# A change to a kernel

A Trainium2 kernel in raw Bass. Each change is traced through the code before it is run; then its result is given, and at the end why.

## The inputs

From the reference program:

~~~python
kernel_name = 'mk_adaln_attn_ffn_d1_seqx_r4_3b4c06'
~~~

The reference program's inputs, by name, type and shape:

~~~text
x: float32 [32, 64, 1024]
itok_B_0_2: int32 [32]
itok_B_0_7: int32 [32]
L0_cond_W: float32 [1024, 1024]
L0_cond_lora_A: float32 [5, 1024, 32]
L0_cond_lora_B_w: float32 [1024, 32]
L0_attn_w_qkv: float32 [1536, 1024]
L0_attn_b_qkv: float32 [1536]
L0_attn_w_o: float32 [1024, 1024]
L0_attn_b_o: float32 [1024]
L0_cond2_W: float32 [1024, 1024]
L0_cond2_Wr: float32 [8, 1024]
L0_cond2_A: float32 [8, 16, 1024]
L0_cond2_B: float32 [8, 1024, 16]
L0_ffn_W_base: float32 [1024, 1024]
L0_ffn_b_base: float32 [1024]
L0_ffn_W_router: float32 [8, 1024]
L0_ffn_A: float32 [8, 16, 1024]
L0_ffn_B: float32 [8, 1024, 16]
~~~

## The kernel

This version passes the check below. Parts that the changes do not touch are left out, as marked.

~~~python
import numpy as np
import concourse.bass as bass
from concourse import mybir
from collections import namedtuple
from contextlib import ExitStack
F32 = mybir.dt.float32
F32R = mybir.dt.float32r
BF16 = mybir.dt.bfloat16
I32 = mybir.dt.int32
ALU = mybir.AluOpType
ACT = mybir.ActivationFunctionType
AX = mybir.AxisListType
P = 128
BATCH, SEQ, D = 32, 64, 1024
TOK = BATCH * SEQ
UNITS = TOK // P
BPU = P // SEQ
KT = D // P
HEADS, KVH, HD = 32, 8, 32
GRP = HEADS // KVH
QUADS = KVH // 4
QKV = (HEADS + 2 * KVH) * HD
QK = (HEADS + KVH) * HD
BANK = 512
NCH = QKV // BANK
LAB, LR = 5, 32
EXP, ER = 8, 16
ERS = EXP * ER
GATED = EXP + ERS
FOUT = D + GATED
FCOLS = FOUT + GATED
FCH = 256
SCALE = float(HD) ** -0.5
LORA_SCALE = 0.5
MOE_SCALE = 2.0
LANG_BIAS = 5.0
HALF = KT // 2
def need(engine, semaphore, value):
    if isinstance(value, int) and value <= 0:
        return
    engine.wait_ge(semaphore, value)
Programs = namedtuple("Programs", "sync scalar gpsimd vector tensor")
def build(nc, a):
    with ExitStack() as ctx:
        names = {}
        def sem(name):
            if name not in names:
                names[name] = ctx.enter_context(nc.semaphore(name))
# ... lines 49 to 65 stand in the diff
        with nc.Block() as block:
            @block.sync
            def _(sp):
                for stage in (folding1, attend, folding2, forward):
                    stage.sync(sp)
            @block.scalar
            def _(act):
                for stage in (folding1, attend, folding2, forward):
                    stage.scalar(act)
            @block.gpsimd
            def _(pool):
# ... lines 77 to 79 left out
            def _(dve):
# ... lines 81 to 83 left out
            def _(pe):
                for stage in (folding1, attend, folding2, forward):
                    stage.tensor(pe)
def halves(c, b):
    flat = c[:, b, :, :].rearrange("p k c -> p (k c)")
    return flat[:, 0:D], flat[:, D:2 * D]
def by_tile(flat):
    return flat.rearrange("p (k t) -> p k t", k=KT)
class Fold:
    TILES = KT + 1
# ... lines 94 to 96 left out
    def __init__(self, sem, tag, psum, ring, c_h, c_l, odd, w_dram, c_dram, lb_dram, last_width,
                 w_raw, w_h, w_l, lb_h, lb_l, out_h, out_l, lora_h, lora_l):
        self.psum, self.ring, self.c_h, self.c_l, self.odd = psum, ring, c_h, c_l, odd
        self.w_dram, self.c_dram, self.lb_dram, self.last_width = w_dram, c_dram, lb_dram, last_width
        self.w_raw, self.w_h, self.w_l, self.lb_h, self.lb_l = w_raw, w_h, w_l, lb_h, lb_l
        self.out_h, self.out_l, self.lora_h, self.lora_l = out_h, out_l, lora_h, lora_l
        self.chunks = c_dram.shape[0]
# ... lines 104 to 107 left out
        self.w_high, self.w_low = sem(f"{tag}_w_high"), sem(f"{tag}_w_low")
        self.chunk_loaded = [sem(f"{tag}_chunk_loaded{h}") for h in range(2)]
        self.chunk_high, self.chunk_low = sem(f"{tag}_chunk_high"), sem(f"{tag}_chunk_low")
        self.done = sem(f"{tag}_tile_done")
        self.out_high, self.out_low = sem(f"{tag}_out_high"), sem(f"{tag}_out_low")
    def later_chunks(self, engine, step):
# ... lines 114 to 118 left out
        for ch in range(2 * pairs + 1 if pairs > 1 else 1, self.chunks):
            last = ch == self.chunks - 1
# ... lines 121 to 131 left out
    def load_chunk(self, sp, ch, h):
        sp.dma_start(self.raw_chunk(h), self.c_dram[bass.ds(ch, 1), :, self.half(h), :].rearrange("o p k c -> (o p) k c")).then_inc(self.chunk_loaded[h], 16)
# ... lines 134 to 147 left out
    def high_w(self, act, k):
        act.wait_ge(self.w_loaded[k], 16)
        act.activation(self.w_h[:, k, :], self.w_raw[k], ACT.Copy).then_inc(self.w_high, 1)
    def high_lora(self, act):
        act.wait_ge(self.lb_loaded, 16)
        act.wait_ge(self.w_low, KT)
        for r in range(0, P, self.lr):
            last = act.activation(self.lb_h[:, :, r:r + self.lr], self.lb_raw, ACT.Copy)
        last.then_inc(self.lb_high, 1)
    def high_out(self, act, i, j, e, width, src):
        dst = self.out_h(i, j, e, width) if i < KT else self.lora_h(j, e, width)
# ... lines 159 to 165 left out
    def high_later(self, act, beside_last):
        def step(j, e, width, last):
            ch = 2 * j + e
            for i in range(self.TILES):
                act.wait_ge(self.done, ch * self.TILES + i + 1)
# ... lines 171 to 177 left out
    def low_half(self, dve, ch, e, h):
        dve.wait_ge(self.chunk_high, 2 * ch + h + 1)
        high = self.c_h[:, self.buffer(e), self.half(h), :]
        dve.tensor_tensor(self.c_l[:, self.buffer(e), self.half(h), :], self.raw_chunk(h), high.bitcast(F32), ALU.subtract).then_inc(self.chunk_low, 1)
# ... lines 182 to 184 left out
    def low_lora(self, dve):
        dve.wait_ge(self.lb_high, 1)
        for r in range(0, P, self.lr):
            rs = slice(r, r + self.lr)
            last = dve.tensor_tensor(self.lb_l[:, :, rs], self.lb_raw, self.lb_h[:, :, rs].bitcast(F32), ALU.subtract)
        last.then_inc(self.lb_low, 1)
    def low_out(self, dve, i, j, e, width, src):
        pairs = [(self.out_l(i, j, e, width), self.out_h(i, j, e, width), src)] if i < KT else self.lora_l(j, e, width, src)
        for lo, hi, part in pairs:
            last = dve.tensor_tensor(lo, part, hi.bitcast(F32), ALU.subtract)
        last.then_inc(self.out_low, 1)
# ... lines 196 to 199 left out
    def low_later(self, dve):
        def step(j, e, width, last):
            ch = 2 * j + e
            for i in range(self.TILES):
                dve.wait_ge(self.out_high, ch * self.TILES + i + 1)
# ... lines 205 to 208 left out
    def low_w(self, dve, k):
        dve.wait_ge(self.w_high, k + 1)
        dve.tensor_tensor(self.w_l[:, k, :], self.w_raw[k], self.w_h[:, k, :].bitcast(F32), ALU.subtract).then_inc(self.w_low, 1)
    def products(self, pe, out, i, k, e, width, start):
        cols = slice(i * P, (i + 1) * P)
# ... lines 214 to 217 left out
        mm = pe.matmul(out, sl, ch, start=False, stop=k == KT - 1, skip_group_check=True)
        if k == KT - 1:
            mm.then_inc(self.done, 1)
    def first(self, pe, k):
        pe.wait_ge(self.w_low, k + 1)
        if k % HALF == 0:
            pe.wait_ge(self.chunk_low, k // HALF + 1)
        for i in range(KT):
            self.products(pe, self.first_ps(i), i, k, 0, FCH, k == 0 and i < self.FIRST)
    def first_lora(self, pe):
        pe.wait_ge(self.lb_low, 1)
        for k in range(KT):
            self.products(pe, self.first_ps(KT), KT, k, 0, FCH, k == 0)
    def later(self, pe):
        def step(j, e, width, last):
            ch = 2 * j + e
            for g in range(0, self.TILES, self.GROUP):
                for k in range(KT):
                    if g == 0 and k % HALF == 0:
                        pe.wait_ge(self.chunk_low, 2 * ch + k // HALF + 1)
                    for i in range(g, g + self.GROUP):
                        if k == 0 and not (isinstance(ch, int) and ch == 1 and g == 0):
# ... lines 240 to 257 stand in the diff
        for r in (slice(LR, 2 * LR), slice(3 * LR, 4 * LR)):
# ... lines 259 to 266 stand in the diff
        for k in range(KT):
            if k < 2:
                fold.load_chunk(sp, 0, k)
            fold.load_w(sp, k)
        fold.load_lora(sp)
        def step(j, e, width, last):
            fold.load_next_chunk(sp, 2 * j + e)
        fold.later_chunks(sp, step)
# ... lines 275 to 294 left out
    def tensor(pe):
        for k in range(KT):
            fold.first(pe, k)
        fold.first_lora(pe)
        fold.later(pe)
    return Programs(sync, scalar, gpsimd, vector, tensor)
def load_unit(sp, sem, a, ring, u, half):
    cols = slice(half * HALF * P, (half + 1) * HALF * P)
    sp.dma_start(ring[:, 3, cols], a["x_t"][bass.ds(u, 1), :, half * HALF:(half + 1) * HALF, :]
                 .rearrange("o p k t -> (o p) (k t)")).then_inc(sem(f"x_in{half}"), 16)
# ... lines 305 to 315 stand in the diff
    b_bc = sb("b_bc", [P, QKV])
    NH = HEADS + KVH
    rot_t = sb("rot_t", [P, 2, NH, HD // 2])
    roped = sb("roped", [P, NH, HD // 2, 2])
    q_h, q_l = (sb(n, [P, BPU, QUADS * GRP, SEQ], F32R) for n in ("q_h", "q_l"))
    keys = sb("keys", [P, QUADS * P])
    k_h, k_l = (sb(n, [P, QUADS, BPU, 4, SEQ], F32R) for n in ("k_h", "k_l"))
    v_hl = sb("v_hl", [P, 2, QUADS, 2, 2, HD], F32R)
    vb_h, vb_l = (sb(n, [P, BPU, QUADS, 2, 4, HD], F32R) for n in ("vb_h", "vb_l"))
    prob = sb("prob", [P, BPU, 2, KVH, SEQ])
    smax, ssum, sinv = (sb(n, [P, BPU, 2, KVH]) for n in ("smax", "ssum", "sinv"))
    pt_h, pt_l = (sb(n, [P, QUADS, 2, 2, P], F32R) for n in ("pt_h", "pt_l"))
    attn = ring[:, 2, :].rearrange("p (k b t) -> p k b t", k=KT, b=BPU)
    cos, sin = sb("cos", [P, HD // 2]), sb("sin", [P, HD // 2])
    hmask = sb("hmask", [P, 4])
    ident = sb("ident", [P, P])
# ... lines 332 to 339 stand in the diff
    x_high, x_low, a_high, a_low = sem("x_high"), sem("x_low"), sem("a_high"), sem("a_low")
    half_done = sem("half_done")
    low_copied, low_t, low_high, low_ready = sem("low_copied"), sem("low_t"), sem("low_high"), sem("low_ready")
    qkv_done, qkv_out = sem("qkv_done"), sem("qkv_out")
    bank_out, low_done = sem("bank_out"), sem("low_done")
    rot_re, rot_im, rotated = sem("rot_re"), sem("rot_im"), sem("rotated")
# ... lines 346 to 349 left out
        sem(n) for n in ("s_done", "s_max", "s_sub", "s_exp", "s_sum", "s_inv", "s_norm"))
    pt_done, pt_high, pt_low = sem("pt_done"), sem("pt_high"), sem("pt_low")
    pv_done, pv_out, stored = sem("pv_done"), sem("pv_out"), sem("attn_stored")
# ... lines 353 to 362 left out
    TURNS = [(0, ["k0", "k1", 0, 1]), (1, [2, 3, 4, 5]), (0, [6, 7])]
# ... lines 364 to 373 left out
    def sync(sp):
        def load_x(u):
            for half in range(2):
                need(sp, x_low, 2 * u + half - 1)
                load_unit(sp, sem, a, ring, u, half)
        def load_a(u):
            need(sp, a_low, u)
            for b in range(BPU):
                lab = sp.value_load(index[0:1, bass.ds(u * BPU + b, 1)], min_val=0, max_val=LAB - 1)
                sp.dma_start(a_raw[:, b, :, :], a["lora_a"][bass.ds(lab, 1), :, :, :].rearrange("o p k r -> (o p) k r")).then_inc(a_in, 16)
        def step(u, main, score, value, nxt):
# ... lines 385 to 388 left out
            if score and not main:
                sp.wait_ge(half_done, 2 * UNITS)
                for k in range(KT):
                    fold2.load_w(sp, k)
                sp.wait_ge(x_low, 2 * UNITS)
                fold2.load_lora(sp)
                fold2.load_next_chunk(sp, 1)
            if value:
                sp.wait_ge(pv_out, 2 * w + 2)
                sp.dma_start(a["attn"][bass.ds(w, 1), :, :].rearrange("o p c -> (o p) c"),
                             attn[:, :, :, :].rearrange("p k b t -> p (k b t)")).then_inc(stored, 16)
        sp.wait_ge(fold1.lb_low, 1)
        for half in range(2):
            load_unit(sp, sem, a, ring, 0, half)
        sp.wait_ge(fold1.done, fold1.TILES * (fold1.chunks - 1))
        sp.dma_start(index[:, :], a["labeler"]).then_inc(index_in, 16)
        sp.wait_ge(index_in, 16)
        load_a(0)
        sp.wait_ge(fold1.done, fold1.TILES * fold1.chunks)
        for dst, src in consts:
            sp.dma_start(dst, src).then_inc(const_in, 16)
# ... lines 410 to 412 left out
        sp.wait_ge(stored, 16 * UNITS)
    def high_x(act, u, half):
        act.wait_ge(x_in[half], 16 * (u + 1))
        need(act, half_done, 2 * u + half - 1)
        act.activation(x_h[:, ks(half), :], x_raw[:, ks(half), :], ACT.Copy).then_inc(x_high, 1)
    def high_a(act, u):
        act.wait_ge(a_in, 32 * (u + 1))
        need(act, low_done, u)
        act.activation(a_h[:, :, :].rearrange("p k (b r) -> p b k r", b=BPU), a_raw[:, :, :, :], ACT.Copy).then_inc(a_high, 1)
# ... lines 422 to 425 left out
    def scalar(act):
        def queries(v, turn, at, n0, n1):
            return act.activation(q_h[:, :, n0:n1, :].rearrange("p b n t -> p n b t"), q_ps(turn, at, n1 - n0), ACT.Copy)
        def values_out(w, b):
# ... lines 430 to 432 left out
            act.activation(attn[:, :, b, :], s_ps[:, b, :].rearrange("p (k t) -> p k t", k=KT), ACT.Copy).then_inc(pv_out, 1)
        def probs_high(w, b):
            act.wait_ge(pt_done, 2 * w + b + 1)
            act.activation(pt_h[:, :, :, :, :].rearrange("p q j g t -> p q (j g t)"), t_ps[:, :, :], ACT.Copy).then_inc(pt_high, 1)
        def step(u, main, score, value, nxt):
            v, w = u - 1, u - 2
            if value:
                probs_high(w, 0)
            if score:
                act.wait_ge(qkv_out, v + 1)
# ... lines 443 to 453 stand in the diff
                        fold2.high_w(act, 0)
                    else:
                        fold2.high_chunk(act, 1, 1)
            if score:
                act.wait_ge(qk_t, 3 * v + 1)
                need(act, k_low, v)
                act.activation(keys[:, :], t_ps[:, 0, 0:QUADS * P], ACT.Copy).then_inc(k_out, 1)
# ... lines 461 to 464 left out
                for c in range(4):
                    last = act.activation(k_h[:, :, :, c, :].rearrange("p q b t -> p (q b) t"), k_tiles(), ACT.Copy, scale=hmask[:, c:c + 1])
                last.then_inc(k_high, 1)
# ... lines 468 to 474 left out
                for b in range(BPU):
                    for h in range(2):
                        last = act.activation(diag(vb_h, b, h), v_hl[b * SEQ:(b + 1) * SEQ, 0, :, :, h, :].bitcast(F32), ACT.Copy)
                last.then_inc(vb_high, 1)
                if not main:
                    fold2.high_w(act, 2)
                    fold2.high_w(act, 3)
            if nxt:
                high_x(act, u + 1, 0)
            if score:
                for b in range(BPU):
                    if not main:
                        fold2.high_w(act, 4 + b)
                    act.wait_ge(s_sub, 2 * v + b + 1)
# ... lines 489 to 505 stand in the diff
                fold2.high_chunk(act, 0, 0)
        act.wait_ge(const_in, 16 * len(consts))
        act.activation(mask_r[:, :], mask_f[:, 0:BANK], ACT.Copy)
        act.activation(mask_l[:, :], mask_f[:, BANK:BANK + P], ACT.Copy).then_inc(mask_ready, 1)
        steps(act, step)
    def gpsimd(pool):
        def split_x(u, half):
            pool.wait_ge(x_high, 2 * u + half + 1)
            pool.tensor_tensor(x_l[:, ks(half), :], x_raw[:, ks(half), :], x_h[:, ks(half), :].bitcast(F32), ALU.subtract).then_inc(x_low, 1)
        def split_a(u):
            pool.wait_ge(a_high, u + 1)
            pool.tensor_tensor(a_l[:, :, :].rearrange("p k (b r) -> p b k r", b=BPU), a_raw[:, :, :, :],
                               a_h[:, :, :].bitcast(F32).rearrange("p k (b r) -> p b k r", b=BPU), ALU.subtract).then_inc(a_low, 1)
        def normalise(v, b):
            pool.wait_ge(s_inv, 2 * v + b + 1)
            rows = prob[:, b, :, :, :].rearrange("p g c k -> p (g c) k")
            pool.tensor_tensor(rows, rows, sinv[:, b, :, :].rearrange("p g c -> p (g c)").unsqueeze(2).to_broadcast([P, 2 * KVH, SEQ]),
                               ALU.mult).then_inc(s_norm, 1)
        def step(u, main, score, value, nxt):
            v = u - 1
            if score:
                pool.wait_ge(rot_re, v + 1)
                pool.tensor_tensor(roped[:, :, :, 0], roped[:, :, :, 0], rot_t[:, 0, :, :], ALU.subtract).then_inc(rotated, 1)
                pool.wait_ge(rot_im, v + 1)
                pool.tensor_tensor(roped[:, :, :, 1], roped[:, :, :, 1], rot_t[:, 1, :, :], ALU.add).then_inc(rotated, 1)
# ... lines 531 to 542 left out
        pool.wait_ge(fold1.done, fold1.TILES * fold1.chunks)
# ... lines 544 to 546 left out
    def vector(dve):
        def rotate(v, part):
            pairs = qkv[:, 0:QK].rearrange("p (h i two) -> p h i two", i=HD // 2, two=2)
            for n, (dst, table) in enumerate(((roped[:, :, :, part], (cos, sin)[part]), (rot_t[:, part, :, :], (sin, cos)[part]))):
                last = dve.tensor_tensor(dst, pairs[:, :, :, n], table[:, :].unsqueeze(1).to_broadcast([P, NH, HD // 2]), ALU.mult)
            last.then_inc((rot_re, rot_im)[part], 1)
        def probs_low(w, b):
            dve.wait_ge(pt_high, 2 * w + b + 1)
            dve.tensor_tensor(pt_l[:, :, :, :, :].rearrange("p q j g t -> p q (j g t)"), t_ps[:, :, :],
                              pt_h[:, :, :, :, :].bitcast(F32).rearrange("p q j g t -> p q (j g t)"), ALU.subtract).then_inc(pt_low, 1)
        def queries(v, turn, at, n0, n1):
            dve.tensor_tensor(q_l[:, :, n0:n1, :].rearrange("p b n t -> p n b t"), q_ps(turn, at, n1 - n0),
                              q_h[:, :, n0:n1, :].bitcast(F32).rearrange("p b n t -> p n b t"), ALU.subtract).then_inc(qk_low, 1)
        def step(u, main, score, value, nxt):
            v, w = u - 1, u - 2
            if value:
                probs_low(w, 0)
            if score:
                dve.wait_ge(qkv_out, v + 1)
                dve.wait_ge(const_in, 16 * len(consts))
                need(dve, rotated, 2 * v)
                need(dve, qk_t, 3 * v)
                rotate(v, 0)
                rotate(v, 1)
# ... lines 571 to 583 stand in the diff
                queries(v, 0, 2, 0, 2)
                dve.wait_ge(qk_high, 3 * v + 2)
                queries(v, 1, 0, 2, 6)
                dve.wait_ge(k_high, v + 1)
                for c in range(4):
                    last = dve.scalar_tensor_tensor(k_l[:, :, :, c, :].rearrange("p q b t -> p (q b) t"), k_tiles(), hmask[:, c:c + 1],
                                                    k_h[:, :, :, c, :].bitcast(F32).rearrange("p q b t -> p (q b) t"), ALU.mult, ALU.subtract)
                last.then_inc(k_low, 1)
                if not main:
# ... lines 593 to 598 left out
                for b in range(BPU):
                    for h in range(2):
                        last = dve.tensor_copy(diag(vb_l, b, h), v_hl[b * SEQ:(b + 1) * SEQ, 1, :, :, h, :].bitcast(F32))
                last.then_inc(vb_low, 1)
# ... lines 603 to 610 left out
                def less_max(b):
# ... lines 612 to 614 left out
                    dve.tensor_tensor(flat(b), scores, row(smax, b).unsqueeze(2).to_broadcast([P, 2 * KVH, SEQ]), ALU.subtract).then_inc(s_sub, 1)
                def inverse_sum(b):
                    dve.wait_ge(s_exp, 2 * v + b + 1)
                    dve.tensor_reduce(row(ssum, b), flat(b), AX.X, ALU.add).then_inc(s_sum, 1)
                    dve.wait_ge(s_sum, 2 * v + b + 1)
                    dve.reciprocal(row(sinv, b), row(ssum, b)).then_inc(s_inv, 1)
                less_max(0)
                if not main:
                    fold2.low_w(dve, 4)
                inverse_sum(0)
# ... lines 625 to 637 stand in the diff
                need(dve, v_low, u)
# ... lines 639 to 653 stand in the diff
            if k == 0:
# ... lines 655 to 677 stand in the diff
        def transpose_qk(v, turns):
            if 0 in turns:
                pe.wait_ge(rotated, 2 * v + 2)
                need(pe, pt_low, 2 * v)
            flat = roped[:, :, :, :].rearrange("p h i two -> p (h i two)")
            for turn in turns:
                to, tiles = TURNS[turn]
                if turn == 2:
                    pe.wait_ge(qk_low, 3 * v + 1)
                for at, n in enumerate(tiles):
                    col = (QUADS * GRP + int(n[1]) if isinstance(n, str) else n) * P
                    mm = pe.transpose(t_ps[:, to, at * P:(at + 1) * P], flat[:, col:col + P], ident[:, :])
                mm.then_inc(qk_t, 1)
        def scores(v, b):
# ... lines 692 to 697 left out
            for g in range(2):
                pe.matmul(s_ps[:, g, :], mask_l[:, :], mask_r[:, :], start=True, stop=False)
                for q in range(QUADS):
                    o = s_ps[:, g, q * 4 * SEQ:(q + 1) * 4 * SEQ]
                    cols = slice(q * GRP + 2 * g, q * GRP + 2 * g + 2)
                    for n, (qq, kk) in enumerate(((q_h, k_h), (q_h, k_l), (q_l, k_h))):
                        mm = pe.matmul(o, qq[:, b, cols, :].rearrange("p g t -> p (g t)"), kk[:, q, b, :, :].rearrange("p c t -> p (c t)"),
                                       start=False, stop=q == QUADS - 1 and n == 2)
            mm.then_inc(s_done, 1)
        def transpose_p(v, b):
# ... lines 708 to 710 left out
            for q in range(QUADS):
                for j in range(2):
                    for g in range(2):
                        at = (j * 2 + g) * P
                        c = q * 4 + j * 2
                        mm = pe.transpose(t_ps[:, q, at:at + P], prob[:, b, g, c:c + 2, :].rearrange("p c k -> p (c k)"), ident[:, :])
            mm.then_inc(pt_done, 1)
        def attend(v, b):
# ... lines 719 to 724 left out
            for q in range(QUADS):
                for j in range(2):
                    for vv, pp in ((vb_h, pt_h), (vb_h, pt_l), (vb_l, pt_h)):
                        mm = pe.matmul(s_ps[:, b, q * 4 * SEQ:(q + 1) * 4 * SEQ], vv[:, b, q, j, :, :].rearrange("p c d -> p (c d)"),
                                       pp[:, q, j, :, :].rearrange("p g t -> p (g t)"), start=n % 6 == 0, stop=n % 6 == 5)
                        n += 1
            mm.then_inc(pv_done, 1)
        def transpose_down(u):
            if isinstance(u, int) and u == 0:
# ... lines 734 to 751 stand in the diff
                if main:
                    project(u, k)
                elif score and k >= 2:
                    if k == 2:
                        pe.wait_ge(qkv_out, UNITS)
                    fold2.first(pe, k - 2)
                elif value and not score and k < 2:
                    fold2.first(pe, KT - 2 + k)
            if main:
                up(u)
        steps(pe, step)
        pe.wait_ge(pv_out, 2 * UNITS)
    return Programs(sync, scalar, gpsimd, vector, tensor), begin
def fold_ffn(nc, a, sem, keep, psum, ring, c_h, c_l, raw7):
    def sb(name, shape, dt=F32R):
        return keep.enter_context(nc.sbuf_tensor(name, shape, dt))
    with nc.sbuf_tensor("w2_raw", [P, KT - 1, D], F32) as raw:
        w_raw = [raw[:, k, :] for k in range(KT - 1)] + [raw7[:, :]]
    g_h, g_l = sb("g_h", [P, FOUT]), sb("g_l", [P, FOUT])
    lb_h, lb_l = sb("lb2_h", [P, KT, P]), sb("lb2_l", [P, KT, P])
    spare = sb("spare", [P, (KT - 1) * D - 2 * FOUT - 2 * KT * P], F32)
    w_h, w_l = sb("w2_h", [P, KT, D]), sb("w2_l", [P, KT, D])
    fr_h, fr_l = sb("fr_h", [P, KT, FCOLS]), sb("fr_l", [P, KT, FCOLS])
    def part(fr):
        return lambda i, j, e, w: fr[:, i, bass.ds((2 * j + e) * FCH, w)] if w == FCH else fr[:, i, FOUT:FCOLS]
    def up(g):
        return lambda j, e, w: g[:, bass.ds((2 * j + e) * FCH, w)]
    fold = Fold(sem, "f2", psum, ring, c_h, c_l, 1, a["w_2"], a["last_t"], a["b2_up"], GATED,
                w_raw, w_h, w_l, lb_h, lb_l, part(fr_h), part(fr_l), up(g_h),
                lambda j, e, w, src: [(up(g_l)(j, e, w), up(g_h)(j, e, w), src)])
    fold.fr_h, fold.fr_l, fold.g_h, fold.g_l, fold.spare = fr_h, fr_l, g_h, g_l, spare
    return fold
def folding_ffn(fold, begin_next):
    def sync(sp):
        def step(j, e, width, last):
            if j > 0:
                fold.load_next_chunk(sp, 2 * j + e)
        fold.later_chunks(sp, step)
    def scalar(act):
        fold.high_first(act)
        fold.high_later(act, begin_next)
    def gpsimd(pool):
        pass
    def vector(dve):
# ... lines 796 to 821 stand in the diff
    def take(*shape, dt=F32):
        at, used[0] = used[0], used[0] + int(np.prod(shape))
        assert used[0] <= fold2.spare.shape[1]
        flat = fold2.spare[:, at:used[0]]
        flat = flat if dt is F32 else flat.bitcast(dt)
        return flat if len(shape) == 1 else flat.rearrange("p (m n) -> p m n", m=shape[0])
    fr_h, fr_l, g_h, g_l = fold2.fr_h, fold2.fr_l, fold2.g_h, fold2.g_l
    wo_h, wo_l = fold2.w_h, fold2.w_l
    at_raw = by_tile(ring[:, 3, :])
# ... lines 831 to 835 left out
    ident = take(P)
    before = take(EXP, EXP)
    experts = take(EXP)
    lang, lang_f = take(UNITS, dt=I32), take(UNITS)
    lang_bias = sb("lang_bias", [P, UNITS, EXP])
    lg, ex, rank, pick, gate = (sb(n, [P, EXP]) for n in ("lg", "ex", "rank", "pick", "gate"))
    above, ties = sb("above", [P, EXP, EXP]), sb("ties", [P, EXP, EXP])
    top, total, share = sb("top", [P, 1]), sb("total", [P, 1]), sb("share", [P, 1])
    z = sb("z", [P, EXP, ER])
    zt_h, zt_l = fold2.lb_h[:, 0, :], fold2.lb_h[:, 1, :]
    w_ps = psum[:, 3:5, :]
    b_ps = psum[:, 0:3, :]
# ... lines 848 to 854 stand in the diff
    at_high, at_low, wo_done = sem("at_high"), sem("at_low"), sem("wo_done")
    x1_ready, x1_t, x1_high, x1_low, x1_biased = (sem(n) for n in ("x1_ready", "x1_t", "x1_high", "x1_low", "x1_biased"))
    lang_step, f_done, up_done, base_done = sem("lang_step"), sem("f_done"), sem("up_done"), sem("base_done")
    route_step, route_exp, z_ready = sem("route_step"), sem("route_exp"), sem("z_ready")
    z_t, z_high, z_low = sem("z_t"), sem("z_high"), sem("z_low")
    out_ready, out_stored = sem("out_ready"), sem("out_stored")
    ROUTE_STEPS = 13
    consts = [(bo_bc[:, :], a["b_o"].partition_broadcast(P)), (bb_bc[:, :], a["b_base"].partition_broadcast(P)),
              (ident[:, :], a["ident"]), (before[:, :, :].rearrange("p e j -> p (e j)"), a["before"]), (experts[:, :], a["experts"])]
    consts += [(lang[b * SEQ:(b + 1) * SEQ, :], a["language"][b, :].partition_broadcast(SEQ)) for b in range(BPU)]
    weights = [(wo_h[:, k, :], wo_l[:, k, :]) for k in range(KT)] + [(bf_h[:, :], bf_l[:, :])]
    weights += [(fr_h[:, ks, D:FOUT], fr_l[:, ks, D:FOUT]) for ks in (slice(0, HALF), slice(HALF, KT))]
    def steps(engine, step):
# ... lines 868 to 870 left out
        step(UNITS - 1, True, True, False)
        step(UNITS, False, True, False)
    def ks(half):
        return slice(half * HALF, (half + 1) * HALF)
    def sync(sp):
        sp.wait_ge(fold2.lb_low, 1)
        for half in range(2):
            load_attn(sp, sem, a, ring, 0, half)
        load_tokens(sp, sem, a, ring, 0)
# ... lines 880 to 891 stand in the diff
                for half in range(2):
                    sp.wait_ge(at_low, 2 * u + half + 1)
                    load_attn(sp, sem, a, ring, u + 1, half)
                sp.wait_ge(x1_ready, 2 * u + 2)
                load_tokens(sp, sem, a, ring, u + 1)
            if gating:
                sp.wait_ge(out_ready, 2 * v + 2)
                sp.dma_start(a["out"][bass.ds(v, 1), :, :].rearrange("o p d -> (o p) d"), x1_out[:, :]).then_inc(out_stored, 16)
        steps(sp, step)
        sp.wait_ge(out_stored, 16 * UNITS)
    def high_attn(act, u, half):
        act.wait_ge(at_in[half], 16 * (u + 1))
        need(act, wo_done, 2 * u)
        act.activation(at_h[:, ks(half), :], at_raw[:, ks(half), :], ACT.Copy).then_inc(at_high, 1)
    def begin(act):
        for half in range(2):
            high_attn(act, 0, half)
# ... lines 909 to 916 stand in the diff
            act.wait_ge(z_t, 2 * v + r + 1)
            act.activation(zt_h[:, :], z_ps[:, 0:P], ACT.Copy).then_inc(z_high, 1)
        def step(u, main, gating, nxt):
            v = u - 1
            if gating:
# ... lines 922 to 924 left out
            if main:
                for half in range(2):
                    act.wait_ge(x1_t, 2 * u + half + 1)
                    act.activation(x1t_h[:, ks(half), :].rearrange("p k t -> p (k t)"), x_ps[:, half, :], ACT.Copy).then_inc(x1_high, 1)
# ... lines 929 to 933 left out
    def gpsimd(pool):
        def split_attn(u, half):
            pool.wait_ge(at_high, 2 * u + half + 1)
            pool.tensor_tensor(at_l[:, ks(half), :], at_raw[:, ks(half), :], at_h[:, ks(half), :].bitcast(F32), ALU.subtract).then_inc(at_low, 1)
        def bias_x(u):
            pool.wait_ge(x_in, 16 * (u + 1))
            pool.tensor_tensor(x_raw, x_raw, bo_bc[:, :], ALU.add).then_inc(x_bias, 1)
        def step(u, main, gating, nxt):
            if main:
                pool.wait_ge(x1_ready, 2 * u + 2)
                need(pool, out_stored, 16 * u)
                pool.tensor_tensor(x1_out[:, :], x1[:, :], bb_bc[:, :], ALU.add).then_inc(x1_biased, 1)
            if nxt:
                split_attn(u + 1, 0)
                split_attn(u + 1, 1)
                bias_x(u + 1)
        pool.wait_ge(consts_in, 16 * len(consts))
        split_attn(0, 0)
        split_attn(0, 1)
# ... lines 953 to 961 stand in the diff
        dve.tensor_tensor(lang_bias[:, :, :], experts[:, :].unsqueeze(1).to_broadcast([P, UNITS, EXP]),
                          lang_f[:, :].unsqueeze(2).to_broadcast([P, UNITS, EXP]), ALU.is_equal).then_inc(lang_step, 1)
# ... lines 964 to 969 stand in the diff
            def link(instruction):
                count[0] += 1
                instruction.then_inc(route_step, 1)
                dve.wait_ge(route_step, steps_before + count[0])
            at = r * GATED
            logits, down = b_ps[:, 2, at:at + EXP], b_ps[:, 2, at + EXP:at + GATED]
# ... lines 976 to 999 left out
            dve.tensor_tensor(zt_l[:, :], z_ps[:, 0:P], zt_h[:, :].bitcast(F32), ALU.subtract).then_inc(z_low, 1)
        def residual(u, half):
# ... lines 1002 to 1006 left out
            cols = slice(half * BANK, (half + 1) * BANK)
            dve.tensor_tensor(x1[:, cols], w_ps[:, half, :], x_raw[:, cols], ALU.add).then_inc(x1_ready, 1)
        def split_x1(u, half):
            dve.wait_ge(x1_high, 2 * u + half + 1)
            dve.tensor_tensor(x1t_l[:, ks(half), :].rearrange("p k t -> p (k t)"), x_ps[:, half, :],
                              x1t_h[:, ks(half), :].rearrange("p k t -> p (k t)").bitcast(F32), ALU.subtract).then_inc(x1_low, 1)
        def step(u, main, gating, nxt):
# ... lines 1014 to 1023 left out
            if gating:
                dve.wait_ge(x1_biased, v + 1)
                for n in range(2):
                    cols = slice(n * BANK, (n + 1) * BANK)
                    dve.wait_ge(base_done, 2 * v + n + 1)
                    dve.tensor_tensor(x1_out[:, cols], b_ps[:, n, :], x1_out[:, cols], ALU.add).then_inc(out_ready, 1)
# ... lines 1030 to 1032 left out
    def tensor(pe):
        def project(u, n, k):
            if n == 0 and k % HALF == 0:
                pe.wait_ge(at_low, 2 * u + k // HALF + 1)
            if n == 0 and isinstance(u, int) and u == 0:
                pe.wait_ge(w_low, k + 1)
            if k == 0:
                need(pe, x1_ready, 2 * u - 1 + n)
            for s, w in ((at_h, wo_h), (at_h, wo_l), (at_l, wo_h)):
                mm = pe.matmul(w_ps[:, n, :], s[:, k, :], w[:, k, n * BANK:(n + 1) * BANK],
# ... lines 1043 to 1049 left out
        def second_up(v):
            pe.wait_ge(z_low, 2 * v + 1)
            for n in (2, 0, 1):
                cols = slice(n * BANK, min((n + 1) * BANK, FOUT))
                o = b_ps[:, 2, GATED:2 * GATED] if n == 2 else b_ps[:, n, :]
                for s, w in ((zt_h, g_h), (zt_h, g_l), (zt_l, g_h)):
                    mm = pe.matmul(o, s[:, :], w[:, cols], start=False, stop=n == 2 and s is zt_l, skip_group_check=n == 2)
                if n == 2:
                    mm.then_inc(up_done, 1)
        def last_up(v):
            pe.wait_ge(z_low, 2 * v + 2)
            for n in range(2):
                for s, w in ((zt_h, bf_h), (zt_h, bf_l), (zt_l, bf_h)):
                    mm = pe.matmul(b_ps[:, n, :], s[:, :], w[:, n * BANK:(n + 1) * BANK], start=False, stop=s is zt_l)
                mm.then_inc(base_done, 1)
        def transpose_x1(u, half):
            pe.wait_ge(x1_ready, 2 * u + half + 1)
            need(pe, x1_low, 2 * u - 1 + half)
            for k in range(half * HALF, (half + 1) * HALF):
                at = (k % HALF) * P
                mm = pe.transpose(x_ps[:, half, at:at + P], x1[:, k * P:(k + 1) * P], ident[:, :])
            mm.then_inc(x1_t, 1)
        def forward(u):
            need(pe, route_step, 2 * u * ROUTE_STEPS)
            for k in range(KT):
                if k % HALF == 0:
                    pe.wait_ge(x1_low, 2 * u + k // HALF + 1)
                for s, w in ((x1t_h, fr_h), (x1t_h, fr_l), (x1t_l, fr_h)):
                    first = k == 0 and s is x1t_h and w is fr_h
                    for n in (2, 0, 1):
                        if first and n < 2:
                            need(pe, out_ready, 2 * u - 1 + n)
                        cols = slice(n * BANK, min((n + 1) * BANK, FCOLS))
                        mm = pe.matmul(b_ps[:, n, 0:cols.stop - cols.start], s[:, k, :], w[:, k, cols],
# ... lines 1084 to 1126 left out
def layout(x):
# ... lines 1128 to 1137 left out
    last = np.concatenate([x["L0_ffn_W_base"], x["L0_ffn_W_router"], x["L0_ffn_A"].reshape(ERS, D)])
# ... lines 1139 to 1147 left out
    part = np.arange(P)
# ... lines 1149 to 1176 left out
~~~

## The check

Each version is built for the chip and then run in the instruction-level simulator with its race detector on. The run must end, and the outputs must be finite and agree with the reference within bounds. A version can fail by a data race, a semaphore race, a deadlock, NaN or inf, wrong values, a read of memory that it has not written, or a refusal by the build. The simulator fills memory that was never written with NaN and refuses most reads of bytes that still belong to an earlier tile.

## Change 1, to the kernel above

~~~diff
--- before.py
+++ after.py
@@ -49,17 +49,23 @@
             return names[name]
         a = dict(a, attn=nc.dram_tensor("attn_scratch", (UNITS, P, KT * P), F32, kind="Internal").ap())
         psum = ctx.enter_context(nc.psum_tensor("psum", [P, 8, BANK], F32))
+        with ExitStack() as shared:
+            _, lb1_h = (shared.enter_context(nc.sbuf_tensor(n, shape, dt)) for n, shape, dt in (
+                ("slots_0_1", [P, 2, D], F32), ("lb_h", [P, KT, P], F32R)))
         ring = ctx.enter_context(nc.sbuf_tensor("ring", [P, 4, D], F32))
         with ExitStack() as shared:
-            raw7, _, x1, x1_out, _, a_raw, index = (shared.enter_context(nc.sbuf_tensor(n, shape, dt)) for n, shape, dt in (
+            raw7, _, x1, x1_out, a_raw, index = (shared.enter_context(nc.sbuf_tensor(n, shape, dt)) for n, shape, dt in (
                 ("w2_raw7", [P, D], F32), ("x_low_place", [P, D], F32), ("x1", [P, D], F32), ("x1_out", [P, D], F32),
-                ("a_split_place", [P, D], F32), ("a_raw", [P, BPU, KT, LR], F32), ("index", [1, BATCH], I32)))
+                ("a_raw", [P, BPU, KT, LR], F32), ("index", [1, BATCH], I32)))
+        with ExitStack() as shared:
+            _, wo_raw = (shared.enter_context(nc.sbuf_tensor(n, shape, F32)) for n, shape in (
+                ("c_h_place", [P, 4, D]), ("wo_raw", [P, 2, D])))
         c_h, c_l = (ctx.enter_context(nc.sbuf_tensor(n, [P, 2, KT, FCH], F32R)) for n in ("c_h", "c_l"))
         with ExitStack() as second:
             fold2 = fold_ffn(nc, a, sem, second, psum, ring, c_h, c_l, raw7)
-            forward, begin_forward = feed_forward(nc, a, sem, second, psum, ring, c_h, c_l, x1, x1_out, fold2)
+            forward, begin_forward = feed_forward(nc, a, sem, second, psum, ring, c_h, c_l, wo_raw, x1, x1_out, fold2)
         with ExitStack() as first:
-            fold1 = fold_qkv(nc, a, sem, first, psum, ring, c_h, c_l)
+            fold1 = fold_qkv(nc, a, sem, first, psum, ring, c_h, c_l, lb1_h)
             attend, begin_attend = attention(nc, a, sem, first, psum, ring, c_h, c_l, a_raw, index, fold1, fold2)
         folding1 = folding_qkv(fold1, begin_attend)
         folding2 = folding_ffn(fold2, begin_forward)
@@ -240,18 +246,24 @@
                             pe.wait_ge(self.out_low, ch * self.TILES + i + 1 - 2 * self.GROUP)
                         self.products(pe, self.tile_ps(e, i, width), i, k, e, width, k == 0)
         self.later_chunks(pe, step)
-def fold_qkv(nc, a, sem, keep, psum, ring, c_h, c_l):
+def fold_qkv(nc, a, sem, keep, psum, ring, c_h, c_l, lb_h):
     def sb(name, shape, dt=F32R, stack=keep):
         return stack.enter_context(nc.sbuf_tensor(name, shape, dt))
     with nc.sbuf_tensor("w_raw", [P, KT, D], F32) as raw:
         w_raw = [raw[:, k, :] for k in range(KT)]
-    p1_h, p1_l = sb("p1_h", [P, NCH, KT, BANK]), sb("p1_l", [P, NCH, KT, BANK])
+    chunks = QKV // FCH
+    p1_h, p1_l = sb("p1_h", [P, chunks - 1, KT, FCH]), sb("p1_l", [P, chunks - 1, KT, FCH])
+    end_h, end_l = sb("end_h", [P, KT, FCH + BPU * LR]), sb("end_l", [P, KT, FCH + BPU * LR])
     pb = sb("pb", [P, QKV])
     with ExitStack() as st:
         w_h, w_l = sb("w_h", [P, KT, D], stack=st), sb("w_l", [P, KT, D], stack=st)
-        lb_h, lb_l = sb("lb_h", [P, KT, P], stack=st), sb("lb_l", [P, KT, P], stack=st)
-    def part(p1):
-        return lambda i, j, e, w: p1[:, bass.ds(j, 1), i, e * FCH:e * FCH + w].rearrange("p o c -> p (o c)")
+        lb_l = sb("lb_l", [P, KT, P], stack=st)
+    def part(p1, end):
+        def columns(i, j, e, w):
+            if isinstance(j, int) and 2 * j + e == chunks - 1:
+                return end[:, i, 0:w]
+            return p1[:, bass.ds(2 * j + e, 1), i, :].rearrange("p o c -> p (o c)")
+        return columns
     def up(j, e, w):
         return pb[:, bass.ds((2 * j + e) * FCH, w)]
     def low_rows(j, e, w, src):
@@ -259,8 +271,8 @@
             out = up(j, e, w)[r]
             yield out, out, src[r]
     fold = Fold(sem, "f1", psum, ring, c_h, c_l, 0, a["w_cond"], a["wqkv_t"], a["lora_b"], FCH,
-                w_raw, w_h, w_l, lb_h, lb_l, part(p1_h), part(p1_l), up, low_rows)
-    fold.p1_h, fold.p1_l, fold.pb = p1_h, p1_l, pb
+                w_raw, w_h, w_l, lb_h, lb_l, part(p1_h, end_h), part(p1_l, end_l), up, low_rows)
+    fold.weights_h, fold.weights_l, fold.pb = (p1_h, end_h), (p1_l, end_l), pb
     return fold
 def folding_qkv(fold, begin_next):
     def sync(sp):
@@ -305,11 +317,10 @@
 def attention(nc, a, sem, keep, psum, ring, c_h, c_l, a_raw, index, fold1, fold2):
     def sb(name, shape, dt=F32):
         return keep.enter_context(nc.sbuf_tensor(name, shape, dt))
-    p1_h, p1_l, pb = fold1.p1_h, fold1.p1_l, fold1.pb
+    w_h, w_l, pb = fold1.weights_h, fold1.weights_l, fold1.pb
     x_raw = by_tile(ring[:, 3, :])
     x_h, x_l = (by_tile(part) for part in halves(c_h, 0))
-    weights = halves(c_l, 0)[0]
-    a_h, a_l = (weights[:, n * KT * BPU * LR:(n + 1) * KT * BPU * LR].rearrange("p (k c) -> p k c", k=KT) for n in range(2))
+    a_h, a_l = (w[1][:, :, FCH:FCH + BPU * LR] for w in (w_h, w_l))
     low4 = sb("low4", [P, 4, LR])
     lows = sb("lows", [P, P], F32R)
     qkv = sb("qkv", [P, QKV])
@@ -332,8 +343,10 @@
     mask_l = sb("mask_l", [P, P], BF16)
     mask_r = sb("mask_r", [P, BANK], BF16)
     mask_f = prob[:, 0, :, :, :].rearrange("p g c k -> p (g c k)")
-    bank = [psum[:, n, :] for n in range(4)]
+    out = [psum[:, n, :].rearrange("p (o c) -> p o c", o=2) for n in range(2)] + [psum[:, 2, 0:FCH], psum[:, 3, 0:FCH]]
+    down_ps = psum[:, 3, FCH:FCH + BPU * LR]
     s_ps, t_ps = psum[:, 4:6, :], psum[:, 6:8, :]
+    low_ps = t_ps[:, 1, 0:P]
     const_in, index_in, mask_ready = sem("const_in"), sem("index_in"), sem("mask_ready")
     x_in = [sem("x_in0"), sem("x_in1")]
     a_in = sem("a_in")
@@ -443,11 +456,9 @@
                 act.activation(v_hl[:, 0, :, :, :, :].rearrange("p q j h d -> p (q j h d)"), qkv[:, QK:QKV], ACT.Copy).then_inc(v_high, 1)
             if value:
                 if not score:
-                    fold2.high_w(act, 7)
+                    fold2.high_lora(act)
                 values_out(w, 0)
                 probs_high(w, 1)
-                if not score:
-                    fold2.high_lora(act)
                 values_out(w, 1)
                 if not main:
                     if score:
@@ -489,17 +500,18 @@
                     act.activation(prob[:, b, :, :, :], prob[:, b, :, :, :], ACT.Exp, scale=SCALE).then_inc(s_exp, 1)
                 if not main:
                     fold2.high_w(act, 6)
+                    fold2.high_w(act, 7)
             if main:
                 act.wait_ge(low_done, u + 1)
                 for b in range(BPU):
                     rows = slice(b * SEQ, (b + 1) * SEQ)
-                    last = act.activation(low4[rows, :, :], bank[3][rows, b * LR:(b + 1) * LR].unsqueeze(1).to_broadcast([SEQ, 4, LR]), ACT.Copy, scale=LORA_SCALE)
+                    last = act.activation(low4[rows, :, :], down_ps[rows, b * LR:(b + 1) * LR].unsqueeze(1).to_broadcast([SEQ, 4, LR]), ACT.Copy, scale=LORA_SCALE)
                 last.then_inc(low_copied, 1)
             if nxt:
                 high_a(act, u + 1)
             if main:
                 act.wait_ge(low_t, u + 1)
-                act.activation(lows[:, :], bank[3][:, P:2 * P], ACT.Copy).then_inc(low_high, 1)
+                act.activation(lows[:, :], low_ps, ACT.Copy).then_inc(low_high, 1)
             if nxt:
                 high_x(act, u + 1, 1)
             if main and not nxt:
@@ -571,13 +583,13 @@
                 dve.wait_ge(v_high, v + 1)
                 dve.tensor_tensor(v_hl[:, 1, :, :, :, :].rearrange("p q j h d -> p (q j h d)"), qkv[:, QK:QKV],
                                   v_hl[:, 0, :, :, :, :].rearrange("p q j h d -> p (q j h d)").bitcast(F32), ALU.subtract).then_inc(v_low, 1)
+            if value and not score:
+                fold2.low_lora(dve)
             if value:
                 probs_low(w, 1)
             if score and not main:
                 fold2.low_w(dve, 0)
             if value and not score:
-                fold2.low_w(dve, 7)
-                fold2.low_lora(dve)
                 fold2.low_chunk(dve, 1, 1)
             if score:
                 dve.wait_ge(qk_high, 3 * v + 1)
@@ -625,13 +637,15 @@
                 less_max(1)
                 if not main:
                     fold2.low_w(dve, 5)
-                    fold2.low_w(dve, 6)
             if main:
                 dve.wait_ge(low_high, u + 1)
                 rows = slice(2 * LR, 4 * LR)
-                dve.tensor_tensor(lows[rows, :], bank[3][rows, P:2 * P], lows[rows, :].bitcast(F32), ALU.subtract).then_inc(low_ready, 1)
+                dve.tensor_tensor(lows[rows, :], low_ps[rows, :], lows[rows, :].bitcast(F32), ALU.subtract).then_inc(low_ready, 1)
             if score:
                 inverse_sum(1)
+            if score and not main:
+                fold2.low_w(dve, 6)
+                fold2.low_w(dve, 7)
             if main:
                 dve.wait_ge(qkv_done, u + 1)
                 need(dve, v_high, u)
@@ -639,15 +653,16 @@
                 need(dve, rot_im, u)
                 dve.wait_ge(const_in, 16 * len(consts))
                 for n in range(NCH):
-                    cols = slice(n * BANK, (n + 1) * BANK)
-                    dve.tensor_tensor(qkv[:, cols], bank[n][:, :], b_bc[:, cols], ALU.add).then_inc(bank_out if n < NCH - 1 else qkv_out, 1)
+                    to, bias = (t[:, n * BANK:(n + 1) * BANK].rearrange("p (o c) -> p o c", o=2) for t in (qkv, b_bc))
+                    dve.tensor_tensor(to, out[n] if n < NCH - 1 else psum[:, 2:4, 0:FCH], bias, ALU.add).then_inc(bank_out if n < NCH - 1 else qkv_out, 1)
             if main and not nxt:
                 fold2.low_chunk(dve, 0, 0)
         steps(dve, step)
     def tensor(pe):
-        def passes(k):
-            for n, (sx, wc, wa) in enumerate(((x_h, p1_h, a_h), (x_h, p1_l, a_l), (x_l, p1_h, a_h))):
-                yield sx, wc, wa, k == 0 and n == 0, k == KT - 1 and n == 2
+        PASSES = ((x_h, w_h), (x_h, w_l), (x_l, w_h))
+        def moving(w, n, k):
+            chunks, end = w
+            return chunks[:, 2 * n:2 * n + 2, k, :] if n < 2 else chunks[:, 4, k, :] if n == 2 else end[:, k, :]
         def project(u, k):
             if k % HALF == 0:
                 pe.wait_ge(x_low, 2 * u + k // HALF + 1)
@@ -655,23 +670,22 @@
                 pe.wait_ge(a_low, u + 1)
             if isinstance(u, int) and u == 0:
                 pe.wait_ge(fold1.out_low, (fold1.chunks - 1) * fold1.TILES + max(k + 1, 2 * fold1.GROUP))
-            def down(sx, wa, first, last):
-                mm = pe.matmul(bank[3][:, 0:BPU * LR], sx[:, k, :], wa[:, k, :], start=first, stop=last)
-                if last:
-                    mm.then_inc(low_done, 1)
-            if k == KT - 1:
-                for sx, wc, wa, first, last in passes(k):
-                    down(sx, wa, first, last)
-            for sx, wc, wa, first, last in passes(k):
-                for n in range(NCH):
-                    if n == 1 and k < KT - 1:
-                        down(sx, wa, first, last)
-                    if first and n < NCH - 1:
-                        need(pe, bank_out, (NCH - 1) * (u - 1) + n + 1)
-                    elif first:
-                        need(pe, qkv_out, u)
-                    mm = pe.matmul(bank[n][:, :], sx[:, k, :], wc[:, n, k, :], start=first, stop=False)
-                if k == KT - 1 and wc is p1_l:
+            def piece(n, sx, w, first):
+                if first and n < NCH - 1:
+                    need(pe, bank_out, (NCH - 1) * (u - 1) + n + 1)
+                elif first:
+                    need(pe, qkv_out, u)
+                to = out[n] if n < 3 else psum[:, 3, 0:FCH + BPU * LR]
+                return pe.matmul(to, sx[:, k, :], moving(w, n, k), start=first, stop=False, skip_group_check=True)
+            last = k == KT - 1
+            if last:
+                for sx, w in PASSES:
+                    mm = piece(3, sx, w, False)
+                mm.then_inc(low_done, 1)
+            for n_pass, (sx, w) in enumerate(PASSES):
+                for n in range(3 if last else 4):
+                    mm = piece(n, sx, w, k == 0 and n_pass == 0)
+                if last and n_pass == 1:
                     transpose_down(u)
             if k % HALF == HALF - 1:
                 mm.then_inc(half_done, 1)
@@ -734,18 +748,22 @@
                 pe.wait_ge(const_in, 16 * len(consts))
                 pe.wait_ge(mask_ready, 1)
             pe.wait_ge(low_copied, u + 1)
-            pe.transpose(bank[3][:, P:2 * P], low4[:, :, :].rearrange("p n r -> p (n r)"), ident[:, :]).then_inc(low_t, 1)
+            pe.transpose(low_ps, low4[:, :, :].rearrange("p n r -> p (n r)"), ident[:, :]).then_inc(low_t, 1)
         def up(u):
             pe.wait_ge(low_ready, u + 1)
             if isinstance(u, int) and u == 0:
                 pe.wait_ge(fold1.out_low, fold1.chunks * fold1.TILES)
-            for n in range(NCH):
-                mm = pe.matmul(bank[n][:, :], lows[:, :], pb[:, n * BANK:(n + 1) * BANK], start=False, stop=True)
+            for n in range(4):
+                cols = pb[:, n * BANK:(n + 1) * BANK].rearrange("p (o c) -> p o c", o=2) if n < 2 else pb[:, (n + 2) * FCH:(n + 3) * FCH]
+                mm = pe.matmul(out[n], lows[:, :], cols, start=False, stop=True, skip_group_check=True)
             mm.then_inc(qkv_done, 1)
         BESIDE = {0: [(transpose_p, 2, 0)], 1: [(attend, 2, 0), (transpose_p, 2, 1)], 2: [(attend, 2, 1), (transpose_qk, 1, (0, 1))],
                   3: [(transpose_qk, 1, (2,))], 4: [(scores, 1, 0)], 6: [(scores, 1, 1)]}
         def step(u, main, score, value, nxt):
             for k in range(KT):
+                if not score and not main and k == 2:
+                    pe.wait_ge(pv_out, 2 * UNITS - 1)
+                    fold2.first_lora(pe)
                 for what, back, which in BESIDE.get(k, []):
                     if (back == 1 and score) or (back == 2 and value):
                         what(u - back, which)
@@ -796,26 +814,26 @@
         fold.low_first(dve)
         fold.low_later(dve)
     def tensor(pe):
-        fold.first_lora(pe)
         fold.later(pe)
     return Programs(sync, scalar, gpsimd, vector, tensor)
-def weight_piece(ring, a, n):
-    slot = ring[:, n % 2, :]
+WEIGHTS = KT + 3
+def weight_slot(n):
+    return (n % 4, n // 4 + 1) if n < KT else (2 + n % 2, KT // 4 + 1 + (n - KT) // 2)
+def weight_piece(ring, wo_raw, a, n):
+    at = weight_slot(n)[0]
+    slot = wo_raw[:, at, :] if at < 2 else ring[:, at - 2, :]
     if n < KT:
         return slot, a["wo_t"][:, n, :]
     if n == KT:
         return slot, a["bf_up"]
     h = n - KT - 1
     return (slot[:, 0:HALF * GATED].rearrange("p (k c) -> p k c", k=HALF), a["gate2_t"][:, h * HALF:(h + 1) * HALF, :])
-def load_weight(sp, sem, ring, a, n):
-    dst, src = weight_piece(ring, a, n)
-    sp.dma_start(dst, src).then_inc(sem(f"w4_in{n % 2}"), 16)
 def load_attn(sp, sem, a, ring, u, half):
     cols = slice(half * HALF * P, (half + 1) * HALF * P)
     sp.dma_start(ring[:, 3, cols], a["attn"][bass.ds(u, 1), :, cols].rearrange("o p c -> (o p) c")).then_inc(sem(f"at_in{half}"), 16)
 def load_tokens(sp, sem, a, ring, u):
     sp.dma_start(ring[:, 2, :], a["x_tok"][bass.ds(u, 1), :, :].rearrange("o p d -> (o p) d")).then_inc(sem("xt_in"), 16)
-def feed_forward(nc, a, sem, keep, psum, ring, c_h, c_l, x1, x1_out, fold2):
+def feed_forward(nc, a, sem, keep, psum, ring, c_h, c_l, wo_raw, x1, x1_out, fold2):
     def sb(name, shape, dt=F32):
         return keep.enter_context(nc.sbuf_tensor(name, shape, dt))
     used = [0]
@@ -848,7 +866,7 @@
     x_ps = psum[:, 5:7, :]
     z_ps = psum[:, 7, :]
     consts_in = sem("consts4_in")
-    w_in = [sem("w4_in0"), sem("w4_in1")]
+    w_in = [sem(f"w4_in{at}") for at in range(4)]
     w_high, w_low = sem("w4_high"), sem("w4_low")
     at_in = [sem("at_in0"), sem("at_in1")]
     x_in, x_bias = sem("xt_in"), sem("x_bias")
@@ -880,12 +898,16 @@
         sp.wait_ge(fold2.w_low, KT)
         for dst, src in consts:
             sp.dma_start(dst, src).then_inc(consts_in, 16)
-        for n in range(len(weights)):
+        for n in range(WEIGHTS):
+            at, times = weight_slot(n)
             if n < 2:
-                sp.wait_ge(fold2.chunk_low, 2 * fold2.chunks - 1 + n)
+                sp.wait_ge(fold2.done, fold2.TILES * (fold2.chunks - 1))
+            elif n < 4:
+                sp.wait_ge(fold2.chunk_low, 2 * fold2.chunks - 3 + n)
             else:
-                sp.wait_ge(w_low, n - 1)
-            load_weight(sp, sem, ring, a, n)
+                sp.wait_ge(w_low, n - 3 if n < KT else n - 1)
+            dst, src = weight_piece(ring, wo_raw, a, n)
+            sp.dma_start(dst, src).then_inc(w_in[at], 16)
         def step(u, main, gating, nxt):
             v = u - 1
             if nxt:
@@ -909,8 +931,9 @@
     def scalar(act):
         def split_weights(which):
             for n in which:
-                act.wait_ge(w_in[n % 2], 16 * (n // 2 + 1))
-                act.activation(weights[n][0], weight_piece(ring, a, n)[0], ACT.Copy).then_inc(w_high, 1)
+                at, times = weight_slot(n)
+                act.wait_ge(w_in[at], 16 * times)
+                act.activation(weights[n][0], weight_piece(ring, wo_raw, a, n)[0], ACT.Copy).then_inc(w_high, 1)
         def gated(v, r):
             act.wait_ge(route_step, (v * 2 + r) * ROUTE_STEPS + 3)
             act.activation(ex[:, :], ex[:, :], ACT.Exp).then_inc(route_exp, 1)
@@ -953,9 +976,6 @@
         bias_x(0)
         steps(pool, step)
     def vector(dve):
-        for n, (hi, lo) in enumerate(weights):
-            dve.wait_ge(w_high, n + 1)
-            dve.tensor_tensor(lo, weight_piece(ring, a, n)[0], hi.bitcast(F32), ALU.subtract).then_inc(w_low, 1)
         dve.wait_ge(consts_in, 16 * len(consts))
         dve.tensor_copy(lang_f[:, :], lang[:, :]).then_inc(lang_step, 1)
         dve.wait_ge(lang_step, 1)
@@ -964,6 +984,9 @@
         dve.wait_ge(lang_step, 2)
         dve.tensor_scalar(lang_bias[:, :, :], lang_bias[:, :, :], LANG_BIAS, None, ALU.mult).then_inc(lang_step, 1)
         dve.wait_ge(lang_step, 3)
+        for n, (hi, lo) in enumerate(weights):
+            dve.wait_ge(w_high, n + 1)
+            dve.tensor_tensor(lo, weight_piece(ring, wo_raw, a, n)[0], hi.bitcast(F32), ALU.subtract).then_inc(w_low, 1)
         def route(v, r):
             steps_before = (v * 2 + r) * ROUTE_STEPS
             count = [0]
~~~

### Trace

1. The hunks in order.
 - `lb1_h` overlays ring slot 2. `a_raw` and `index` drop 4 KiB. `wo_raw` is placed 16 KiB above the base of `c_h`.
 - `fold_qkv`: `p1` becomes five 256-column chunks plus `end_h/end_l` of 320 columns.
 - `attention`: `a_h/a_l` move into columns 256:320 of `end`. `out` covers banks 0 to 3, `down_ps` is bank 3 columns 256:320, and `low_ps = t_ps[:, 1, 0:P]` is bank 7.
 - Scalar and vector: `high_w(7)`, `low_w(6)`, `low_w(7)`, `high_lora` and `low_lora` come earlier, and the reads of the low product use `down_ps` and `low_ps`.
 - Tensor: `project`, `transpose_down` and `up` are rewritten, and `fold2.first_lora` moves into the attention tail.
 - `feed_forward`: four weight slots with four semaphores, and the vector weight loop goes after the language setup.

2. `lb1_h`. Slots 0 and 1 take 8 KiB, so `lb_h` lies on `ring[:, 2, :]`. Does raw data land there? `load_unit` (slot 3) waits for `fold1.lb_low`, and `fold2.load_lora` waits for `x_low`, which guards slot 3, so `lb_raw` is slot 3. Slot 2 is first rewritten by `values_out(0, 0)`, long after fold1 has finished. Closed.

3. `a_raw`, `index`. They now start at `c_l[:, 0]`. fold1 has 6 chunks; chunk 4 is the last in buffer 0. `sp.wait_ge(fold1.done, fold1.TILES * (fold1.chunks - 1))` waits for 45, which covers chunk 4. Closed.

4. Space in the attention phase. Ring and c take 49152 B, `p1` 81920, `end` 20480, `pb` 6144: 157696. The attention tensors add 69904, giving 227600. The passing forward phase already holds 49152 + 28672 + 65536 + 82944 + 1708 = 228012, so the new total fits under a size already accepted. The fold1 peak is 157696 + 65536 + 4096 = 227328, unchanged.

5. Chunk indexing. Chunk 5 must meet `isinstance(j, int)`. Its loop `range(2 * pairs + 1 if pairs > 1 else 1, self.chunks)` handles the tail in Python, so with the last chunk static j = 2, e = 1 and it goes to `end`. `moving` gives n=0 chunks 0,1; n=1 chunks 2,3; n=2 chunk 4; n=3 chunk 5 plus `a`. The evacuation `psum[:, 2:4, 0:FCH]` is chunks 4,5, matching qkv columns 1024:1536. `up` takes pb columns 1024:1280 and 1280:1536 for n=2,3. Correct.

6. Bank 3. Its first matmul clears the bits and writes 320 columns, and later ones accumulate. At k=7, piece 3 runs before the others and increments `low_done`; the loop `range(3 if last else 4)` then leaves bank 3 alone while ScalarE reads `down_ps`. `up` writes it only after `low_ready`. The next unit waits for `qkv_out`. The rewrite of `a_h` for u+1 waits for `low_done`, by which time every read of `a_h` is over. Closed.

7. Bank 7 in the steady state. `scores(u-1, ·)` at k=4,6 multiplies q_l, whose producers are VectorE readers of `t_ps`; its wait lines are left out, but it cannot run correctly before them. `up(u)` waits for `low_ready` before the next `transpose_p`. The steady state is ordered.

8. Bank 7 at unit 0. Who still uses it from fold1? The definition of `tile_ps` is left out, so banks must come from its users. `fold2.first` runs while `s_ps` and `t_ps` are live, so its eight tiles sit in banks 0 to 3. The new `first_lora` waits only for `pv_out >= 31`, which frees bank 4 and not bank 5, so tile 8 of chunk 0 sits in bank 4. In fold2 group 0 of chunk 1 has no `out_low` wait (`not (... ch == 1 and g == 0)`), and its tiles interleave over k, each with its own `start`, so they need separate banks. TILES = 9 and the lag of `2 * self.GROUP` fit GROUP = 3, so they take banks 5, 6, 7. Tiles 6, 7, 8 of an odd chunk reuse them, in natural order with tile 8 in bank 7.

9. The last fold1 chunk is chunk 5, odd. Its tile 8 is evacuated on VectorE by `low_out`, which reads the PSUM part and raises `out_low` to 54. What orders that read before `pe.transpose(low_ps, ...)` at u=0?
 - `project(0, 7)` waits for 45 + max(8, 6) = 53, one short of tile 8.
 - `transpose_down(0)` waits for `const_in`, `mask_ready` and `low_copied`. The constants follow `fold1.done` = 54, which is matmul completion. `low_copied` comes from ScalarE after `low_done`. This orders ScalarE's own read of tile 8, not VectorE's.
 - `x_low` and `a_low` come from GpSimd, whose printed chain uses `fold1.done`, ScalarE and DMA.
 - The wait for 54, `pe.wait_ge(fold1.out_low, fold1.chunks * fold1.TILES)`, stands in `up(0)`, after the transpose.
 The transpose writes bank 7 columns 0:128 on all partitions. VectorE's tile-8 read covers rows 32:64 and 96:128 of the 256-column tile. The bytes overlap and no printed wait orders them. Formerly the transpose went to bank 3. The Trainium skill's PSUM page has a TensorE write and a VectorE read of one bank and quadrant collide unless kept apart. In time VectorE would normally be long finished, but that is no ordering.

10. Attention tail. `high_lora` still waits for `w_low` = 8, and `low_w(6)`, `low_w(7)` now stand at the end of the preceding step, so it is satisfied. `raw7` is then free before ScalarE's `high_chunk(1, 1)`. TensorE does attend(15,0) at k=1, ScalarE copies it, and `pv_out` reaches 31 without needing attend(15,1). No cycle.

11. Weight slots. n=0..7 use slots n%4; n=8,9,10 use 2,3,2. Slot 2 counts 1,2,3,4 for n=2,6,8,10. n=4 waits for `w_low` 1, n=8 for 7, n=9 for 8, n=10 for 9; each covers the slot's last reader. Slots 0,1 lie in `c_l[:, 0]`; fold2 chunk 3 is its last user, covered by done = 36. The language setup needs only constants issued earlier on SyncE. Closed.

12. Weighing. Chunk indexing, accumulation, the tail and the weight ring hold. The one opening is in step 9: the first low-rank transpose writes bank 7 with no order against VectorE's read of fold1's last tile. It depends on the inferred bank of tile 8; in bank 5 or 6 the conflict would vanish. The forecast is a data race reported at unit 0.

Verdict before the run: it fails with a data race (chance of passing: 32 in 100).

### Result

The version failed with a data race.

~~~text
PsumBankConflict: PSUM bank conflict (core 0): PE WRITE(psum) and the earlier DVE READ(psum) both use PSUM bank 7, partitions 32-63, and nothing orders them: the earlier instruction is DVE instruction #83 and engine PE is only synchronized with DVE instructions through #82.
Prior Instruction I-1668 : DVE TensorTensor wait:S[f1_out_high]>=54 out=[dt.float32r@pb_set+50432:[[1536, 32], [1, 256]]] in=[dt.float32@psum_set+134656:[[4096, 32], [1, 256]], dt.float32@pb_set+50432:[[1536, 32], [1, 256]]] op=AluOpType.subtract 
Current Instruction I-3477 :  PE Matmult wait:S[low_copied]>=1 out=[dt.float32@psum_set+3584:[[4096, 128], [1, 128]]] in=[dt.float32@ident_set:[[128, 128], [1, 128]], dt.float32@low4_set:[[128, 128], [1, 128]]] start_tensor_calc=True stop_tensor_calc=True is_transpose=True tile_size=(128, 128) tile_position=(0, 0)  update:S[low_t]++1
~~~

## Trying a fix

Step 9 found this: VectorE's #83, fold1's last tile 8 in bank 7, against the PE transpose into `low_ps` at unit 0. A repair can supply `out_low` at 54 before that write, inside `transpose_down`, rather than only in `up`.

~~~diff
--- before.py
+++ after.py
@@ -748,4 +748,5 @@
                 pe.wait_ge(const_in, 16 * len(consts))
                 pe.wait_ge(mask_ready, 1)
+                pe.wait_ge(fold1.out_low, fold1.chunks * fold1.TILES)
             pe.wait_ge(low_copied, u + 1)
             pe.transpose(low_ps, low4[:, :, :].rearrange("p n r -> p (n r)"), ident[:, :]).then_inc(low_t, 1)
~~~

The count 6 * 9 = 54 is raised by the last VectorE subtraction of fold1, so both row blocks of tile 8 are read before the transpose. VectorE reaches 54 without anything that TensorE does in unit 0, so no cycle arises. The remaining risk is a second fault behind the first, in the attention tail or the weight slots, where some bank and buffer choices are inferred; their printed waits hold when recounted. Chance of passing: 88 in 100.

The patched version passed the check.

The run confirms that the wait for 54 ahead of the transpose closes the reported conflict and that nothing else fails the check; the patched version was not run on a chip. The patch cures the fault. It gives up only the freedom of the unit 0 transpose, and of the third pass of `project(0, 7)` that TensorE issues behind it, to precede VectorE's last fold1 subtraction. The same wait in `up(0)` is now redundant. The attention tail and the weight slots were not tested alone.

## Why change 1 failed

The rule is in the message and in the Trainium skill's PSUM page: a TensorE write and a VectorE read of one bank and quadrant must be kept apart. Before the change the transpose wrote `bank[3][:, P:2 * P]`, a different bank, so the wait for 54 could stand behind it in `up(0)`.

On a chip an overlap would raise `PSUM_COLLISION`, and a transpose landing first would spoil the low part of `pb`. Whether the timing ever meets is not run.

The trace in hindsight. The forecast of the failure was right, and by the right cause. Steps 8 and 9 decided it, and both hold where it counted: the bank of the last tile, and the one `out_low` increment that no wait covered before the transpose.

Step 1 is wrong in one item: `low_w(6)` does not come earlier but later, since it moves from before `inverse_sum(1)` to after it. Nothing in the failure turns on that, and step 10 places it rightly, at the end of the preceding step.

Step 8 inferred the banks because `tile_ps` is left out; the message confirms its key result, bank 7 for tile 8 of the last chunk. Its placing of the other tiles stays inferred. Steps 2 and 7 leaned on left-out lines, for `lb_raw` and for the waits in `scores`. The patched version passes the check with those parts unchanged, as it does with the attention tail and the weight slots of steps 10 and 11; for a chip that settles nothing.

To carry over. When a result moves to another PSUM bank, list the last accesses that other engines make to the new bank in the preceding phase, reads and writes alike, and check that something orders each of them before the first write there, such as a wait for a count that covers it, and not merely before a later matmul.
